# A change to a kernel

A Trainium2 kernel in Tile for eight cores. Each change is traced through the code before it is run; then its result is given, and at the end why.

## The inputs

From the reference program:

~~~python
kernel_name = 'mk_sandwich_d1_jaxref_r4_2db92d'
_drawn_inputs = setup_float32
def setup_float32(seed: int=0):
    np.random.seed(seed)
    _w = jnp.asarray
    def _L0_attn_setup():
        import jax, jax.numpy as jnp
        import numpy as np
        DIM = 256
        EPS = 1e-05
        def _layernorm(x, w, b):
            mu = jnp.mean(x, axis=-1, keepdims=True)
            var = jnp.mean(jnp.square(x - mu), axis=-1, keepdims=True)
            return (x - mu) * jax.lax.rsqrt(var + EPS) * w + b
        key = jax.random.key(0)
        ks = jax.random.split(key, 7)
        C = DIM
        x = jax.random.normal(ks[0], (4, 1024, C), dtype=jnp.float32)
        norm_w = jnp.ones((C,), dtype=jnp.float32)
        norm_b = jnp.zeros((C,), dtype=jnp.float32)
        s = 1.0 / np.sqrt(C)
        qkv_w = jax.random.uniform(ks[1], (3 * C, C), dtype=jnp.float32, minval=-s, maxval=s)
        qkv_b = jax.random.uniform(ks[2], (3 * C,), dtype=jnp.float32, minval=-s, maxval=s)
        proj_w = jax.random.uniform(ks[3], (C, C), dtype=jnp.float32, minval=-s, maxval=s)
        proj_b = jax.random.uniform(ks[4], (C,), dtype=jnp.float32, minval=-s, maxval=s)
        return {'x': x, 'norm_w': norm_w, 'norm_b': norm_b, 'qkv_w': qkv_w, 'qkv_b': qkv_b, 'proj_w': proj_w, 'proj_b': proj_b}
    _L0_attn_in = _L0_attn_setup()
    def _L0_ffn_setup():
        import jax, jax.numpy as jnp
        import numpy as np
        B, M, D = (4, 512, 256)
        N, P = (64, 32)
        key = jax.random.key(0)
        k1, k2, k3, k4 = jax.random.split(key, 4)
        x = jax.random.normal(k1, (B, M, D), dtype=jnp.float32)
        phi = jax.random.normal(k2, (D, N, P), dtype=jnp.float32) * (1.0 / np.sqrt(D))
        W = jax.random.normal(k3, (N, D, D), dtype=jnp.float32) * (1.0 / np.sqrt(D))
        b = jax.random.normal(k4, (N, D), dtype=jnp.float32) * 0.01
        return {'x': x, 'phi': phi, 'W': W, 'b': b}
    _L0_ffn_in = _L0_ffn_setup()
    _d = {'L0_attn_x': _L0_attn_in['x'], 'L0_attn_norm_w': _L0_attn_in['norm_w'], 'L0_attn_norm_b': _L0_attn_in['norm_b'], 'L0_attn_qkv_w': _L0_attn_in['qkv_w'], 'L0_attn_qkv_b': _L0_attn_in['qkv_b'], 'L0_attn_proj_w': _L0_attn_in['proj_w'], 'L0_attn_proj_b': _L0_attn_in['proj_b'], 'L0_ffn_phi': _L0_ffn_in['phi'], 'L0_ffn_W': _L0_ffn_in['W'], 'L0_ffn_b': _L0_ffn_in['b']}
    _x0 = _d['L0_attn_x']
    _d['L0_attn_x'] = jax.random.normal(jax.random.fold_in(jax.random.key(0), 1), (2, 2048, 256), dtype=_x0.dtype)
    del _x0
    return _d
def setup_float32(seed=0):
    import zlib
    import numpy as np
    out = dict(_drawn_inputs(seed))
    spreads = {'L0_attn_norm_w': (1.0, 0.2), 'L0_attn_norm_b': (0.0, 0.1)}
    factors = {'L0_attn_proj_b': 8.0, 'L0_ffn_b': 8.0}
    for name, (base, spread) in spreads.items():
        noise = np.random.default_rng([zlib.crc32(name.encode()), seed]).standard_normal(out[name].shape)
        drawn = base * np.exp(spread * noise) if base else spread * noise
        out[name] = jnp.asarray(drawn.astype(out[name].dtype))
    for name, factor in factors.items():
        out[name] = (out[name] * factor).astype(out[name].dtype)
    return out
def setup_inputs():
    return {k: jnp.asarray(v).astype(jnp.bfloat16) for k, v in setup_float32(0).items()}
~~~

## The kernel

This version passes the check below. Lines that stand in the diff are not repeated here, as marked.

~~~python
from contextlib import ExitStack
from concourse import bass, mybir
from concourse.replica_groups import get_cc_xor_peer_info
GROUPS = [list(range(8))]
EPS = 1e-5
LIMIT = (24.0 / 16.0) ** 2
def input_shard_spec():
    cores = ("core_a", "core_b", "hbm")
    return {
        "L0_attn_x": (None, cores, None),
        "L0_ffn_W": (cores, None, None),
        "L0_ffn_b": (cores, None),
    }
def kernel(tc, ins, outs):
    nc = tc.nc
    bf = mybir.dt.bfloat16
    f32 = mybir.dt.float32
    A = mybir.ActivationFunctionType
    O = mybir.AluOpType
    E = mybir.EngineType
    x_d = ins["L0_attn_x"]
    out = outs[0]
    V, S_, G, P = nc.vector, nc.scalar, nc.gpsimd, nc.tensor
    with ExitStack() as es:
        cp = es.enter_context(tc.sbuf_pool(name="cp", bufs=1))
        wp = es.enter_context(tc.sbuf_pool(name="wp", bufs=2))
        psum = es.enter_context(tc.tile_pool(name="psum", bufs=1, space=bass.MemoryType.PSUM))
        turns = {"a": 0, "b": 0, "y": 0}
        def ps(tag, shape, name, dt=None):
            n = {"a": 2, "b": 3, "y": 1}[tag]
            i = turns[tag] % n
            turns[tag] += 1
            return psum.tile(shape, dt or f32, name=name, tag=f"{tag}{i}")
        def T(name, shape, dt=bf):
            return cp.tile(shape, dt, name=name)
        es.enter_context(tc.manual_schedule(engines={E.PE, E.DVE, E.Activation, E.SP, E.Pool}))
        x = T("x", [128, 4, 256])
        nc.sync.dma_start(out=x[:, 0:2, :], in_=x_d[0].rearrange("(j p) f -> p j f", p=128))
        nc.scalar.dma_start(out=x[:, 2:4, :], in_=x_d[1].rearrange("(j p) f -> p j f", p=128))
        qkv = T("qkv", [128, 6, 256])
        qkv_d = ins["L0_attn_qkv_w"].rearrange("(t p) c -> p t c", p=128)
        w_bc = T("w_bc", [128, 256])
        b_bc = T("b_bc", [128, 256])
        nc.sync.dma_start(out=b_bc[:], in_=ins["L0_attn_norm_b"][:].unsqueeze(0).to_broadcast([128, 256]))
        nc.sync.dma_start(out=qkv[:, 4:6, :], in_=qkv_d[:, 4:6, :])
        nc.sync.dma_start(out=w_bc[:], in_=ins["L0_attn_norm_w"][:].unsqueeze(0).to_broadcast([128, 256]))
        nc.sync.dma_start(out=qkv[:, 0:4, :], in_=qkv_d[:, 0:4, :])
        pw = T("pw", [128, 2, 256])
        nc.sync.dma_start(out=pw[:], in_=ins["L0_attn_proj_w"].rearrange("(t p) c -> p t c", p=128))
        qbias = T("qbias", [128, 6])
        nc.sync.dma_start(out=qbias[:], in_=ins["L0_attn_qkv_b"].rearrange("(t p) -> p t", p=128))
        pbz = T("pbz", [128, 256])
        G.memset(pbz[:], 0.0)
        nc.sync.dma_start(out=pbz[127:128, :], in_=ins["L0_attn_proj_b"][:].unsqueeze(0))
        phi = [T(f"phi{k}", [128, 2048]) for k in range(2)]
        phi_d = ins["L0_ffn_phi"].rearrange("(k p) n q -> p k (n q)", p=128)
        W = [T(f"W{k}", [128, 4, 2, 256]) for k in range(2)]
        W_d = ins["L0_ffn_W"].rearrange("n (k p) e -> p n k e", p=128)
        yb = T("yb", [128, 2, 256])
        zero = T("zero", [128, 512])
        V.memset(zero[:], 0.0)
        epst = T("epst", [128, 1], f32)
        V.memset(epst[:], EPS)
        warm = T("warm", [128, 1], f32)
        S_.activation(warm[:], epst[:], A.Sqrt)
        ident = T("ident", [128, 128])
        nident = T("nident", [128, 128])
        for tile_, val in ((ident, 1.0), (nident, -1.0)):
            G.memset(tile_[:], 0.0)
            G.affine_select(out=tile_[:], in_=tile_[:], pattern=[[-1, 128]], base=0,
                            channel_multiplier=1, compare_op=O.not_equal, fill=val)
        fin = [T(f"fin{t}", [128, 8, 256]) for t in range(4)]
        V.memset(fin[0][:, 1:8, :], 0.0)
# ... lines 74 to 81 stand in the diff
        tall = T("tall", [128, 4, 256])
        sls = [T(f"sls{g}", [128, 8, 256]) for g in range(4)]
        slr = [T(f"slr{g}", [128, 8, 256]) for g in range(4)]
        ysb = [T(f"ysb{q}", [128, 2, 256]) for q in range(2)]
# ... lines 86 to 93 stand in the diff
        def dummy(n):
            wps = ps("y", [128, 512], "wps")
            for i in range(n):
                P.matmul(wps[:], lhsT=zero[:, 0:128], rhs=zero[:], start=i == 0, stop=i == n - 1)
        st = T("st", [128, 4, 6], f32)
        mv = T("mv", [128, 4, 2], f32)
        vv = T("vv", [128, 4], f32)
        rsq = T("rsq", [128, 4], f32)
# ... lines 102 to 123 stand in the diff
                for j in range(2):
# ... lines 125 to 136 stand in the diff
        cb = T("cb", [128, 6], f32)
        s255 = T("s255", [128, 6], f32)
        qw = T("qw", [128, 6, 256])
        wt = T("wt", [128, 6, 256])
        for o in (4, 5, 0, 1, 2, 3):
            G.tensor_tensor(out=junk[:, o, :], in0=qkv[:, o, :], in1=b_bc[:], op=O.mult)
        def cbsum(o):
            S_.activation(junk[:, o, :], junk[:, o, :], A.Identity, accum_out=cb[:, o:o + 1])
        def fold_w(a, b):
            V.tensor_tensor(out=qw[:, a:b, :], in0=qkv[:, a:b, :], in1=w_bc[:].unsqueeze(1).to_broadcast([128, b - a, 256]), op=O.mult)
        def fold_s(a, b):
            V.tensor_copy(out=s255[:, a:b], in_=qw[:, a:b, 255])
        def fold_x(a, b):
            for o in range(a, b):
                V.tensor_scalar(out=wt[:, o, 0:255], in0=qw[:, o, 0:255], scalar1=s255[:, o:o + 1], scalar2=None, op0=O.subtract)
        def col255(a, b):
# ... lines 153 to 195 stand in the diff
            if k == 0:
                V.tensor_tensor(out=g4[b][:], in0=gr[b][:, 0:4, :], in1=gr[b][:, 4:8, :], op=O.add)
            elif k == 1:
                V.tensor_tensor(out=g4[b][:, 0:2, :], in0=g4[b][:, 0:2, :], in1=g4[b][:, 2:4, :], op=O.add)
# ... lines 200 to 370 stand in the diff
            if dc == 0:
                V.tensor_scalar(out=dst, in0=src, scalar1=sg, scalar2=S[:, i:i + 1], op0=O.mult, op1=O.add)
            else:
                S_.activation(dst, src, A.Identity, scale=sg, bias=S[:, i:i + 1])
        def ssend(g):
            inc = cc.remote_dma_broadcast_einops(slr[g][:], sls[g][:], remote_sem=sems[3 + g], rearrange="R p S f -> S p R f")
            cc.wait_inc(sems[3 + g], inc, acquire=[slr[g][:]])
        s4 = [T(f"s4{g}", [128, 4, 256]) for g in range(4)]
        ss = [T(f"ss{g}", [128, 256]) for g in range(4)]
        def slsum(g, k):
            if k == 0:
                V.tensor_tensor(out=s4[g][:], in0=slr[g][:, 0:4, :], in1=slr[g][:, 4:8, :], op=O.add)
            elif k == 1:
                V.tensor_tensor(out=s4[g][:, 0:2, :], in0=s4[g][:, 0:2, :], in1=s4[g][:, 2:4, :], op=O.add)
            else:
                V.tensor_tensor(out=ss[g][:], in0=s4[g][:, 0, :], in1=s4[g][:, 1, :], op=O.add)
        def ymm(q):
            yp = ps("y", [128, 2, 256], "yp")
            for b in range(2):
                for dc in range(2):
                    for i in range(4):
                        g = 2 * q + i // 2
                        h = i % 2
                        c0 = (2 * b + dc) * 64 + h * 32
                        n = 2 * g + h
                        P.matmul(yp[32 * i:32 * i + 32, b, :], lhsT=ss[g][:, c0:c0 + 32], rhs=W[n // 4][:, n % 4, dc, :],
                                 start=dc == 0, stop=dc == 1, tile_position=(0, 32 * i))
            V.tensor_tensor(out=ysb[q][:], in0=yp[:], in1=yb[:, q, :].unsqueeze(1).to_broadcast([128, 2, 256]), op=O.add)
            inc = cc.remote_dma_broadcast_einops(ey[q][:, :, :, 0:256], ysb[q][:], remote_sem=sems[7 + q], repeat="R p b e -> S p R b e")
            cc.wait_inc(sems[7 + q], inc, acquire=[ey[q][:]])
        PT = [T(f"PT{k}", [128, 2, 512]) for k in range(8)]
        def lT(k):
            lp = ps("a", [128, 2, 512], "lp")
            for h in range(2):
                blk = 2 * k + h
                for kc in range(2):
# ... lines 407 to 415 stand in the diff
        ztp = ps("b", [128, 2, 512], "ztp", bf)
        for t in range(4):
            for kc in range(2):
                P.transpose(ztp[:, kc, t * 128:t * 128 + 128], z[t][:, kc * 128:kc * 128 + 128], ident[:])
        V.tensor_copy(out=zT[:], in_=ztp[:])
        order = ((0, 0), (0, 1), (1, 0), (1, 1))
        for g in range(2):
            for bd in order:
                smm(g, *bd)
            ssend(g)
            if g == 0:
                nrow = ps("y", [1, 128], "nrow")
                P.matmul(nrow[:], lhsT=nmax[:], rhs=ident[:], start=True, stop=True)
                ntop = T("ntop", [1, 1], f32)
# ... lines 430 to 447 stand in the diff
        lT(0)
        lT(1)
        ymm(0)
        lT(2)
        lT(3)
        for k in range(3):
            slsum(2, k)
        for k in range(3):
            slsum(3, k)
        lT(4)
        lT(5)
        ymm(1)
        lT(6)
        lT(7)
        unsafe = nc.values_load(flag[0:1, 0:1], engines=[E.PE, E.DVE, E.Activation], min_val=0, max_val=1)
        with tc.If(unsafe > 0):
            for t in range(4):
                lt = [ps("a", [128, 2, 512], "lt") for _ in range(2)]
                mx = wp.tile([128, 2], f32, name="mx")
                nmx = wp.tile([128, 1], f32, name="nmx")
                et = wp.tile([128, 2048], bf, name="et")
                for h in range(2):
                    for i in range(2):
                        c = (2 * h + i) * 512
                        for kc in range(2):
                            P.matmul(lt[h][:, i, :], lhsT=zT[:, kc, t * 128:t * 128 + 128], rhs=phi[kc][:, c:c + 512], start=kc == 0, stop=kc == 1)
                    V.tensor_reduce(out=mx[:, h:h + 1], in_=lt[h][:].rearrange("p i f -> p (i f)"), op=O.max, axis=mybir.AxisListType.X)
                V.tensor_tensor(out=nmx[:], in0=mx[:, 0:1], in1=mx[:, 1:2], op=O.max)
                V.tensor_scalar(out=nmx[:], in0=nmx[:], scalar1=-1.0, scalar2=None, op0=O.mult)
                for h in range(2):
                    S_.activation(et[:, h * 1024:h * 1024 + 1024], lt[h][:].rearrange("p i f -> p (i f)"), A.Exp, bias=nmx[:])
                for h in range(2):
                    tr = ps("b", [128, 4, 2, 128], "tr", bf)
                    for k in range(4):
                        for q in range(2):
                            c = (8 * h + 2 * k + q) * 128
                            P.transpose(tr[:, k, q, :], et[:, c:c + 128], ident[:])
# ... lines 485 to 493 stand in the diff
                fps[t] = ps("b" if t < 3 else "y", [128, 257], "fp")
            for k in range(8):
                P.matmul(fps[t][:], lhsT=PT[k][:, q, t * 128:t * 128 + 128], rhs=ey[q][:, k, t // 2, 0:257],
                         start=q == 0 and k == 0, stop=q == 1 and k == 7)
        st3 = [T(f"st3{t}", [128, 6], f32) for t in range(4)]
        mv3 = [T(f"mv3{t}", [128, 2], f32) for t in range(4)]
        ss3 = [T(f"ss3{t}", [128, 1], f32) for t in range(4)]
        sd3 = [T(f"sd3{t}", [128, 1], f32) for t in range(4)]
        r4 = [T(f"r4{t}", [128, 1], f32) for t in range(4)]
        fc = [T(f"fc{t}", [128, 256]) for t in range(4)]
        def norm(t):
            fp = fps[t]
            S_.activation(ss3[t][:], fp[:, 256:257], A.Square, scale=EPS ** 0.5)
            V.bn_stats(out=st3[t][:], in_=fp[:, 0:256])
            V.bn_aggr(out=mv3[t][:], in_=st3[t][:])
            S_.activation(sd3[t][:], mv3[t][:, 1:2], A.Sqrt, bias=ss3[t][:])
            V.tensor_scalar(out=fc[t][:], in0=fp[:, 0:256], scalar1=mv3[t][:, 0:1], scalar2=None, op0=O.subtract)
            V.reciprocal(out=r4[t][:], in_=sd3[t][:])
        def deliver(t):
            b, j = divmod(t, 2)
            V.scalar_tensor_tensor(out=fin[t][:, 0, :], in0=fc[t][:], scalar=r4[t][:], in1=x1[t][:], op0=O.mult, op1=O.add)
            masks = {}
            for arm in tc.SwitchCoreId([E.Pool], n=128):
                r = arm.logical % 8
                if r:
                    to = get_cc_xor_peer_info(arm.logical, r, node_id_4=arm.node_id_4)
                    cc.remote_dma(fin[t][:, r, :], fin[t][:, 0, :], remote_sem=sems[9 + t], pid=to.peer_pid,
                                  routing_id=to.peer_routing_id, dma_engine_mask=to.peer_dma_mask)
                else:
                    total = 0
                    for k in range(1, 8):
                        frm = get_cc_xor_peer_info(arm.logical + k, k, node_id_4=arm.node_id_4)
                        total += frm.peer_dma_mask.bit_count()
                    cc.wait_inc(sems[9 + t], total, acquire=[fin[t][:, 1:8, :]])
            nc.sync.dma_start(out=out[b].rearrange("(r j p) e -> j p r e", r=8, j=2)[j], in_=fin[t][:])
        for t, q in ((0, 0), (1, 0), (0, 1), (1, 1), (2, 0), (2, 1), (3, 0), (3, 1)):
            omm(t, q)
        for t in range(4):
            norm(t)
            deliver(t)
~~~

## The check

Each version is built for the chip and then run in the instruction-level simulator with its race detector on. The run must end, and the outputs must be finite and agree with the reference within bounds. A version can fail by a data race, a semaphore race, a deadlock, NaN or inf, wrong values, a read of memory that it has not written, or a refusal by the build. The simulator fills memory that was never written with NaN and refuses most reads of bytes that still belong to an earlier tile. Tile gives a tile its slot at its first write; tiles of one tag take their slots in the order in which the code first writes them, while other ready work may be reordered; a deadlock over slots is found when the kernel is built. The race detector takes semaphore waits and drains, with what follows from them, as order. Queue order serves between TensorE's matmuls and transposes, except in the row-tile case below; on another engine it does not order a compute instruction's write after an earlier compute instruction's read, whatever the distance. It also counts as data races, when nothing orders them, two engines on one PSUM bank and 32-partition quadrant, reads included; two matmuls from different row tiles of one tiling mode into one bank and quadrant; and two Pool instructions in which different Q7 cores both read or both write the same 16 partitions, the cores being counted from each operand's start partition. A wait on an engine's compute instruction covers its earlier compute instructions. Most reads of SBUF or PSUM bytes last written under another tensor's name are refused, padding included.

## Change 1, to the kernel above

~~~diff
--- before.py
+++ after.py
@@ -74,8 +74,6 @@
         V.memset(fin[1][:, 1:8, :], 0.0)
         ones = T("ones", [128, 1])
         V.memset(ones[:], 1.0)
-        mhalf = T("mhalf", [128, 2], f32)
-        V.memset(mhalf[:], -0.5)
         gs = [T(f"gs{b}", [128, 8, 64]) for b in range(2)]
         gr = [T(f"gr{b}", [128, 8, 64]) for b in range(2)]
         tsb = T("tsb", [64, 256])
@@ -86,8 +84,6 @@
         ey = [T(f"ey{q}", [128, 8, 2, 258]) for q in range(2)]
         for q in range(2):
             G.memset(ey[q][:, :, :, 256:258], 1.0)
-        for t in range(2, 4):
-            G.memset(fin[t][:, 1:8, :], 0.0)
         so = [g[:] for g in gr] + [tall[:]] + [s[:] for s in slr] + [e[:] for e in ey] + [f[:] for f in fin]
         cc = es.enter_context(tc.collective(replica_groups=GROUPS, shared_outs=so, sems=13))
         sems = cc.sems
@@ -102,22 +98,29 @@
         xm = [T(f"xm{t}", [128, 256]) for t in range(4)]
         ru = [T(f"ru{t}", [128, 256]) for t in range(4)]
         dummy(9)
+        nmx = T("nmx", [128, 4], f32)
+        for t in range(4):
+            V.bn_stats(out=st[:, t, :], in_=x[:, t, :])
+        for t in range(4):
+            V.bn_aggr(out=mv[:, t, :], in_=st[:, t, :])
+        V.tensor_scalar(out=vv[:], in0=mv[:, :, 1], scalar1=1.0 + EPS, scalar2=EPS * EPS, op0=O.mult, op1=O.add)
+        V.tensor_scalar(out=nmx[:], in0=mv[:, :, 0], scalar1=-1.0, scalar2=None, op0=O.mult)
+        V.reciprocal(out=rsq[:], in_=vv[:])
+        for t in range(4):
+            S_.activation(xm[t][:, 255:256], vv[:, t:t + 1], A.Sqrt)
+        def center(t):
+            V.tensor_scalar(out=xm[t][:, 0:255], in0=x[:, t, 0:255], scalar1=mv[:, t, 0:1], scalar2=None, op0=O.subtract)
+        center(0)
+        center(1)
+        S_.activation(ru[0][:], xm[0][:], A.Identity, scale=rsq[:, 0:1])
+        V.tensor_scalar(out=ru[1][:], in0=xm[1][:], scalar1=rsq[:, 1:2], scalar2=None, op0=O.mult)
+        center(2)
+        center(3)
+        S_.activation(ru[2][:], xm[2][:], A.Identity, scale=rsq[:, 2:3])
+        V.tensor_scalar(out=ru[3][:], in0=xm[3][:], scalar1=rsq[:, 3:4], scalar2=None, op0=O.mult)
         gp = []
         for h in range(2):
-            p = slice(2 * h, 2 * h + 2)
             tt = (2 * h, 2 * h + 1)
-            for t in tt:
-                V.bn_stats(out=st[:, t, :], in_=x[:, t, :])
-            for t in tt:
-                V.bn_aggr(out=mv[:, t, :], in_=st[:, t, :])
-            V.tensor_scalar(out=vv[:, p], in0=mv[:, p, 1], scalar1=1.0 + EPS, scalar2=EPS * EPS, op0=O.mult, op1=O.add)
-            V.reciprocal(out=rsq[:, p], in_=vv[:, p])
-            for t in tt[::-1]:
-                S_.activation(xm[t][:, 255:256], vv[:, t:t + 1], A.Sqrt)
-            for t in tt:
-                V.tensor_scalar(out=xm[t][:, 0:255], in0=x[:, t, 0:255], scalar1=mv[:, t, 0:1], scalar2=None, op0=O.subtract)
-            V.tensor_scalar(out=ru[tt[1]][:], in0=xm[tt[1]][:], scalar1=rsq[:, tt[1]:tt[1] + 1], scalar2=None, op0=O.mult)
-            S_.activation(ru[tt[0]][:], xm[tt[0]][:], A.Identity, scale=rsq[:, tt[0]:tt[0] + 1])
             g_ = ps("a", [128, 2, 256], "gp")
             gp.append(g_)
             for kc in range(2):
@@ -125,12 +128,8 @@
                     P.matmul(g_[:, kc, :], lhsT=xm[tt[j]][:, kc * 128:kc * 128 + 128], rhs=ru[tt[j]][:],
                              start=j == 0, stop=j == 1)
         def gs_evac(b):
-            o_ = gs[b][:].rearrange("p s (k j) -> p k s j", k=4)
-            i_ = gp[b][:].rearrange("p k (c s j) -> p (k c) s j", c=2, s=8)
-            if b == 0:
-                S_.copy(out=o_, in_=i_)
-            else:
-                V.tensor_copy(out=o_, in_=i_)
+            S_.copy(out=gs[b][:].rearrange("p s (k j) -> p k s j", k=4),
+                    in_=gp[b][:].rearrange("p k (c s j) -> p (k c) s j", c=2, s=8))
             inc = cc.remote_dma_broadcast_einops(gr[b][:], gs[b][:], remote_sem=sems[b], rearrange="R p S f -> S p R f")
             cc.wait_inc(sems[b], inc, acquire=[gr[b][:]])
         junk = T("junk", [128, 6, 256])
@@ -153,43 +152,16 @@
             V.tensor_tensor(out=wt[:, a:b, 255], in0=cb[:, a:b], in1=qbias[:, a:b], op=O.add)
         ve = T("ve", [128, 4], f32)
         rho = T("rho", [128, 4], f32)
+        rq = T("rq", [128, 4], f32)
         evv = T("evv", [128, 4], f32)
         diag = [T(f"diag{t}", [128, 128]) for t in range(4)]
-        fold_w(4, 6)
-        fold_s(4, 6)
-        V.tensor_scalar(out=ve[:], in0=mv[:, :, 1], scalar1=EPS, scalar2=None, op0=O.add)
-        gs_evac(0)
-        gs_evac(1)
-        V.reciprocal(out=ve[:], in_=ve[:])
-        V.tensor_scalar(out=evv[:], in0=vv[:], scalar1=EPS, scalar2=None, op0=O.mult)
-        fold_x(4, 6)
-        V.tensor_tensor(out=ve[:], in0=ve[:], in1=vv[:], op=O.mult)
-        cbsum(4)
-        cbsum(5)
+        xc = [T(f"xc{t}", [128, 256]) for t in range(4)]
         pwT = T("pwT", [128, 2, 256])
+        xmT = T("xmT", [128, 2, 512])
+        Am = T("Am", [128, 2, 256])
+        Qm = T("Qm", [128, 2, 256])
         ptp = ps("b", [128, 2, 256], "ptp", bf)
-        for oc in range(2):
-            for ec in range(2):
-                P.transpose(ptp[:, oc, ec * 128:ec * 128 + 128], pw[:, ec, oc * 128:oc * 128 + 128], ident[:])
-        S_.copy(out=pwT[:], in_=ptp[:])
-        col255(4, 6)
         utp = ps("b", [128, 2, 512], "utp", bf)
-        xmT = T("xmT", [128, 2, 512])
-        for kc in range(2):
-            for t in range(4):
-                P.transpose(utp[:, kc, t * 128:t * 128 + 128], xm[t][:, kc * 128:kc * 128 + 128], ident[:])
-        qp = ps("b", [128, 2, 256], "qp")
-        Qm = T("Qm", [128, 2, 256])
-        for ic in range(2):
-            for oc in range(2):
-                P.matmul(qp[:, ic, :], lhsT=wt[:, 4 + oc, ic * 128:ic * 128 + 128], rhs=pwT[:, oc, :],
-                         start=oc == 0, stop=oc == 1)
-        S_.copy(out=Qm[:], in_=qp[:])
-        S_.activation(rho[:], ve[:], A.Sqrt)
-        nc.sync.dma_start(out=phi[0][:], in_=phi_d[:, 0, :])
-        V.tensor_copy(out=phi[1][0:1, 0:1], in_=gs[1][0:1, 0, 0:1])
-        nc.sync.dma_start(out=phi[1][:], in_=phi_d[:, 1, :])
-        fold_w(0, 4)
         gsum = T("gsum", [128, 2, 2, 32])
         g4 = [T(f"g4{b}", [128, 4, 64]) for b in range(2)]
         def gtree(b, k):
@@ -200,171 +172,238 @@
             else:
                 V.tensor_tensor(out=gsum[:, :, b, :], in0=g4[b][:, 0, :].rearrange("p (k j) -> p k j", k=2),
                                 in1=g4[b][:, 1, :].rearrange("p (k j) -> p k j", k=2), op=O.add)
+        for oc in range(2):
+            for ec in range(2):
+                P.transpose(ptp[:, oc, ec * 128:ec * 128 + 128], pw[:, ec, oc * 128:oc * 128 + 128], ident[:])
+        for kc in range(2):
+            for t in range(4):
+                P.transpose(utp[:, kc, t * 128:t * 128 + 128], xm[t][:, kc * 128:kc * 128 + 128], ident[:])
+        fold_w(4, 6)
+        V.tensor_scalar(out=ve[:], in0=mv[:, :, 1], scalar1=EPS, scalar2=None, op0=O.add)
+        fold_s(4, 6)
+        V.reciprocal(out=rq[:], in_=ve[:])
+        gs_evac(0)
+        gs_evac(1)
+        fold_x(4, 6)
+        cbsum(4)
+        cbsum(5)
+        V.tensor_copy(out=pwT[:], in_=ptp[:])
+        V.tensor_tensor(out=rq[:], in0=rq[:], in1=vv[:], op=O.mult)
+        col255(4, 6)
+        qp = ps("b", [128, 2, 256], "qp")
+        for ic in range(2):
+            for oc in range(2):
+                P.matmul(qp[:, ic, :], lhsT=wt[:, 4 + oc, ic * 128:ic * 128 + 128], rhs=pwT[:, oc, :],
+                         start=oc == 0, stop=oc == 1)
+        for kc in range(2):
+            S_.copy(out=xmT[:, kc, :], in_=utp[:, kc, :])
+        S_.activation(rho[:], rq[:], A.Sqrt)
+        S_.copy(out=Qm[:], in_=qp[:])
+        nc.sync.dma_start(out=phi[0][:], in_=phi_d[:, 0, :])
+        V.tensor_copy(out=phi[1][0:1, 0:1], in_=gs[1][0:1, 0, 0:1])
+        nc.sync.dma_start(out=phi[1][:], in_=phi_d[:, 1, :])
+        fold_w(0, 4)
         gtree(0, 0)
         fold_s(0, 4)
         gtree(0, 1)
         fold_x(0, 1)
         gtree(0, 2)
-        fold_x(1, 4)
+        gtree(1, 0)
+        fold_x(1, 2)
+        gtree(1, 1)
+        fold_x(2, 3)
+        gtree(1, 2)
+        fold_x(3, 4)
         for o in range(4):
             cbsum(o)
-        dummy(9)
+        dummy(8)
         tp = ps("b", [64, 256], "tp")
-        for k in range(3):
-            gtree(1, k)
         for kc in range(2):
             P.matmul(tp[:], lhsT=gsum[:, kc].rearrange("p b j -> p (b j)"), rhs=Qm[:, kc, :], start=kc == 0, stop=kc == 1)
-        col255(0, 4)
         V.tensor_copy(out=tsb[:], in_=tp[:])
-        ap_ = ps("b", [128, 2, 256], "ap")
-        Am = T("Am", [128, 2, 256])
-        for ic in range(2):
-            for oc in range(2):
-                P.matmul(ap_[:, ic, :], lhsT=wt[:, oc, ic * 128:ic * 128 + 128], rhs=wt[:, 2 + oc, :],
-                         start=oc == 0, stop=oc == 1)
-        S_.copy(out=xmT[:], in_=utp[:])
-        S_.mul(out=Am[:], in_=ap_[:], mul=1.0 / 16.0)
-        rps = [ps("a", [128, 512], f"rp{j}") for j in range(2)]
-        Rm = [T(f"Rm{j}", [128, 512]) for j in range(2)]
-        def rmm(jc):
-            for ic in range(2):
-                P.matmul(rps[jc][:], lhsT=Am[:, ic, jc * 128:jc * 128 + 128], rhs=xmT[:, ic, :], start=ic == 0, stop=ic == 1)
-        rmm(0)
-        rmm(1)
-        for t in range(4):
-            G.tensor_tensor(out=diag[t][:], in0=ident[:], in1=rho[:, t:t + 1].to_broadcast([128, 128]), op=O.mult)
         inc = 0
         for i in range(4):
             inc += cc.remote_dma_broadcast_einops(tall[:, i, :], tsb[16 * i:16 * i + 16, :], remote_sem=sems[2],
                                                   repeat="R p e -> S (R p) e")
         cc.wait_inc(sems[2], inc, acquire=[tall[:]])
+        col255(0, 4)
+        V.tensor_scalar(out=evv[:], in0=vv[:], scalar1=EPS, scalar2=None, op0=O.mult)
+        dummy(2)
+        ap_ = ps("b", [128, 2, 256], "ap")
+        for ic in range(2):
+            for oc in range(2):
+                P.matmul(ap_[:, ic, :], lhsT=wt[:, oc, ic * 128:ic * 128 + 128], rhs=wt[:, 2 + oc, :],
+                         start=oc == 0, stop=oc == 1)
+        S_.mul(out=Am[:], in_=ap_[:], mul=1.0 / 16.0)
+        for t in range(4):
+            V.tensor_scalar(out=xc[t][:], in0=x[:, t, :], scalar1=mv[:, t, 0:1], scalar2=None, op0=O.subtract)
+        for t in range(4):
+            G.tensor_tensor(out=diag[t][:], in0=ident[:], in1=rho[:, t:t + 1].to_broadcast([128, 128]), op=O.mult)
+        sqp = [T(f"sqp{k}", [128, 2048]) for k in range(2)]
+        for h in range(2):
+            c = slice(512 * h, 512 * h + 512)
+            G.tensor_tensor(out=sqp[1][:, c], in0=phi[1][:, c], in1=phi[1][:, c], op=O.mult)
+        for t in range(2, 4):
+            G.memset(fin[t][:, 1:8, :], 0.0)
+        dummy(2)
+        rps = [ps("b", [128, 512], f"rp{j}") for j in range(2)]
+        Rm = [T(f"Rm{j}", [128, 512]) for j in range(2)]
+        for jc in range(2):
+            for ic in range(2):
+                P.matmul(rps[jc][:], lhsT=Am[:, ic, jc * 128:jc * 128 + 128], rhs=xmT[:, ic, :], start=ic == 0, stop=ic == 1)
+        V.tensor_copy(out=Rm[1][:], in_=rps[1][:])
         S_.copy(out=Rm[0][:], in_=rps[0][:])
-        V.tensor_copy(out=Rm[1][:], in_=rps[1][:])
         for k in range(2):
             V.tensor_copy(out=W[k][0:1, 0, 0, 0:1], in_=tsb[0:1, 0:1])
             nc.sync.dma_start(out=W[k][:], in_=W_d[:, 4 * k:4 * k + 4])
         for i in range(4):
             nc.sync.dma_start(out=yb[32 * i:32 * i + 32, :, :],
                               in_=ins["L0_ffn_b"][i::4, :].unsqueeze(0).to_broadcast([32, 2, 256]))
-        S_.activation(warm[:], epst[:], A.Exp)
-        sqp = [T(f"sqp{k}", [128, 2048]) for k in range(2)]
-        S_.activation(sqp[0][:], phi[0][:], A.Square)
-        S_.activation(sqp[1][:, 1024:2048], phi[1][:, 1024:2048], A.Square)
-        for h in range(2):
-            c = slice(512 * h, 512 * h + 512)
-            G.tensor_tensor(out=sqp[1][:, c], in0=phi[1][:, c], in1=phi[1][:, c], op=O.mult)
+        def pair(ap, j):
+            return ap.rearrange("p (b j) -> p j b", j=2)[:, j]
         x1 = [T(f"x1{t}", [128, 256]) for t in range(4)]
         z = [T(f"z{t}", [128, 256]) for t in range(4)]
+        ac = [T(f"ac{t}", [128, 256]) for t in range(4)]
+        junk3 = [T(f"junk3{b}", [128, 256]) for b in range(2)]
         st2 = [T(f"st2{t}", [128, 6], f32) for t in range(4)]
         mv2 = [T(f"mv2{j}", [128, 2, 2], f32) for j in range(2)]
-        v2 = [T(f"v2{j}", [128, 2], f32) for j in range(2)]
-        r2 = [T(f"r2{j}", [128, 2], f32) for j in range(2)]
-        v3 = [T(f"v3{t}", [128, 1], f32) for t in range(4)]
-        r3 = [T(f"r3{t}", [128, 1], f32) for t in range(4)]
-        mr2 = [T(f"mr2{j}", [128, 2], f32) for j in range(2)]
-        m3 = [T(f"m3{j}", [128, 2], f32) for j in range(2)]
-        sq3 = [T(f"sq3{t}", [128, 1], f32) for t in range(4)]
-        junk3 = [T(f"junk3{b}", [128, 256]) for b in range(2)]
+        small = {n: [T(f"{n}{j}", [128, 2], f32) for j in range(2)]
+                 for n in ("v2", "rc2", "r2", "nma", "ma2", "e1", "e2", "q", "qq", "lo", "sq3", "dv", "v3", "sd3", "r3", "r23")}
+        v2, rc2, r2, nma, ma2, e1, e2, q_, qq, lo, sq3, dv, v3, sdx, r3, r23 = small.values()
+        dg3 = [T(f"dg3{t}", [128, 128]) for t in range(4)]
+        dg23 = [T(f"dg23{t}", [128, 128]) for t in range(4)]
         zT = T("zT", [128, 2, 512])
         zd = [T(f"zd{j}", [128, 2, 128]) for j in range(2)]
-        ops = {}
+        ops, sps = {}, {}
+        def fixed(o_, t, more):
+            tok = slice(t * 128, t * 128 + 128)
+            P.matmul(o_, lhsT=diag[t][:], rhs=x[:, t, :], start=True, stop=False)
+            P.matmul(o_, lhsT=xmT[:, 1, tok], rhs=pbz[:], start=False, stop=False)
+            if more:
+                P.matmul(o_, lhsT=ident[:], rhs=x[:, t, :], start=False, stop=False)
+        def attn(o_, t):
+            tok = slice(t * 128, t * 128 + 128)
+            for kc in range(2):
+                P.matmul(o_, lhsT=Rm[kc][:, tok], rhs=tall[:, 2 * (t // 2) + kc, :], start=False, stop=kc == 1)
+        order4 = (0, 2, 1, 3)
         for j in range(2):
             op_ = ps("a", [128, 2, 512], "op")
             for b in range(2):
+                ops[2 * b + j] = op_[:, b, 0:256]
+                fixed(ops[2 * b + j], 2 * b + j, False)
+        for t in order4:
+            sp_ = ps("b" if t != 2 else "y", [128, 256], "sp_")
+            sps[t] = sp_[:]
+            fixed(sps[t], t, True)
+        for t in (0, 2):
+            attn(ops[t], t)
+        for t in (0, 2):
+            attn(sps[t], t)
+        for t in (1, 3):
+            attn(ops[t], t)
+        for t in (1, 3):
+            attn(sps[t], t)
+        def stats2(j, b):
+            V.bn_stats(out=st2[2 * b + j][:], in_=ops[2 * b + j])
+        def sums(j):
+            for b in range(2):
                 t = 2 * b + j
-                tok = slice(t * 128, t * 128 + 128)
-                o_ = op_[:, b, 0:256]
-                ops[t] = o_
-                P.matmul(o_, lhsT=diag[t][:], rhs=x[:, t, :], start=True, stop=False)
-                P.matmul(o_, lhsT=xmT[:, 1, tok], rhs=pbz[:], start=False, stop=False)
-        for j in range(2):
-            for b in range(2):
-                t = 2 * b + j
-                tok = slice(t * 128, t * 128 + 128)
-                for kc in range(2):
-                    P.matmul(ops[t], lhsT=Rm[kc][:, tok], rhs=tall[:, 2 * b + kc, :], start=False, stop=kc == 1)
-        def pair(ap, j):
-            return ap.rearrange("p (b j) -> p j b", j=2)[:, j]
-        for j in range(2):
-            for b in range(2):
-                V.bn_stats(out=st2[2 * b + j][:], in_=ops[2 * b + j])
+                S_.activation(junk3[b][:], sps[t], A.Square, bias=nmx[:, t:t + 1], accum_out=sq3[j][:, b:b + 1])
+        def var2(j):
             for b in range(2):
                 V.bn_aggr(out=mv2[j][:, b, :], in_=st2[2 * b + j][:])
-            V.tensor_tensor(out=v2[j][:], in0=mv2[j][:, :, 1], in1=pair(evv[:], j), op=O.add)
-            G.tensor_tensor(out=r2[j][:], in0=v2[j][:], in1=mhalf[:], op=O.pow)
-        def x1_mm(j, b):
+            va, ma = mv2[j][:, :, 1], mv2[j][:, :, 0]
+            V.tensor_scalar(out=nma[j][:], in0=ma, scalar1=-1.0, scalar2=None, op0=O.mult)
+            V.tensor_tensor(out=v2[j][:], in0=va, in1=pair(evv[:], j), op=O.add)
+            V.tensor_tensor(out=ma2[j][:], in0=ma, in1=ma, op=O.mult)
+            V.tensor_tensor(out=e1[j][:], in0=va, in1=pair(mv[:, :, 1], j), op=O.add)
+            V.reciprocal(out=rc2[j][:], in_=v2[j][:])
+            S_.activation(r2[j][:], rc2[j][:], A.Sqrt)
+            V.tensor_tensor(out=e2[j][:], in0=e1[j][:], in1=ma2[j][:], op=O.add)
+            V.tensor_tensor(out=q_[j][:], in0=va, in1=rc2[j][:], op=O.mult)
+        def centered(j, b):
             t = 2 * b + j
-            V.scalar_tensor_tensor(out=x1[t][:], in0=ops[t], scalar=r2[j][:, b:b + 1], in1=x[:, t, :], op0=O.mult, op1=O.add)
-        def sq(j, b):
-            t = 2 * b + j
-            S_.activation(junk3[b][:], x1[t][:], A.Square, scale=-1.0, bias=m3[j][:, b:b + 1], accum_out=sq3[t][:])
-        def ln3_var(j, b):
-            t = 2 * b + j
-            V.tensor_scalar(out=v3[t][:], in0=sq3[t][:], scalar1=1.0 / 256.0, scalar2=EPS, op0=O.mult, op1=O.add)
-            G.tensor_tensor(out=r3[t][:], in0=v3[t][:], in1=mhalf[:, 0:1], op=O.pow)
-        def z_mm(j, b):
-            t = 2 * b + j
-            V.tensor_scalar(out=z[t][:], in0=x1[t][:], scalar1=m3[j][:, b:b + 1], scalar2=r3[t][:], op0=O.subtract, op1=O.mult)
+            if b == 0:
+                V.tensor_scalar(out=ac[t][:], in0=ops[t], scalar1=mv2[j][:, b, 0:1], scalar2=None, op0=O.subtract)
+            else:
+                S_.activation(ac[t][:], ops[t], A.Identity, bias=nma[j][:, b:b + 1])
+        def var3(j):
+            for b in range(2):
+                c = slice(b, b + 1)
+                V.scalar_tensor_tensor(out=dv[j][:, c], in0=sq3[j][:, c], scalar=1.0 / 256.0, in1=e2[j][:, c], op0=O.mult, op1=O.subtract)
+            V.tensor_tensor(out=qq[j][:], in0=q_[j][:], in1=pair(ve[:], j), op=O.add)
+            V.tensor_scalar(out=lo[j][:], in0=qq[j][:], scalar1=-1.0, scalar2=EPS, op0=O.mult, op1=O.add)
+            for b in range(2):
+                c = slice(b, b + 1)
+                V.scalar_tensor_tensor(out=v3[j][:, c], in0=dv[j][:, c], scalar=r2[j][:, c], in1=lo[j][:, c], op0=O.mult, op1=O.max)
+            for b in range(2):
+                c = slice(b, b + 1)
+                S_.activation(sdx[j][:, c], v3[j][:, c], A.Sqrt, bias=qq[j][:, c])
+        def rstd3(j):
+            V.reciprocal(out=r3[j][:], in_=sdx[j][:])
+            for b in range(2):
+                V.tensor_scalar(out=dg3[2 * b + j][:], in0=(ident, nident)[b][:], scalar1=r3[j][:, b:b + 1], scalar2=None, op0=O.mult)
+            V.tensor_tensor(out=r23[j][:], in0=r2[j][:], in1=r3[j][:], op=O.mult)
+            for b in range(2):
+                V.tensor_scalar(out=dg23[2 * b + j][:], in0=(ident, nident)[b][:], scalar1=r23[j][:, b:b + 1], scalar2=None, op0=O.mult)
         def zdiff(j):
             zdp = ps("b", [128, 2, 128], "zdp")
             for kc in range(2):
                 c = slice(kc * 128, kc * 128 + 128)
-                P.matmul(zdp[:, kc, :], lhsT=z[j][:, c], rhs=ident[:], start=True, stop=False)
-                P.matmul(zdp[:, kc, :], lhsT=z[2 + j][:, c], rhs=nident[:], start=False, stop=True)
-            return zdp
-        for j in range(2):
-            V.tensor_tensor(out=mr2[j][:], in0=mv2[j][:, :, 0], in1=r2[j][:], op=O.mult)
-            x1_mm(j, 0)
-            V.tensor_tensor(out=m3[j][:], in0=mr2[j][:], in1=pair(mv[:, :, 0], j), op=O.add)
-            sq(j, 0)
-            if j == 1:
-                ln3_var(0, 0)
-            x1_mm(j, 1)
-            sq(j, 1)
-        dummy(12)
-        nrm = ps("b", [128, 16], "nrm")
-        for blk in range(16):
-            for k in range(2):
-                P.matmul(nrm[:, blk:blk + 1], lhsT=sqp[k][:, blk * 128:blk * 128 + 128], rhs=ones[:], start=k == 0, stop=k == 1)
-        dummy(3)
-        ln3_var(0, 1)
-        z_mm(0, 0)
-        ln3_var(1, 0)
-        z_mm(0, 1)
-        ln3_var(1, 1)
-        nmax = T("nmax", [128, 1])
-        V.tensor_reduce(out=nmax[:], in_=nrm[:], op=O.max, axis=mybir.AxisListType.X)
-        zdp0 = zdiff(0)
-        V.tensor_copy(out=zd[0][:], in_=zdp0[:])
-        z_mm(1, 0)
-        z_mm(1, 1)
+                for i, (a_, d_) in enumerate(((xc, dg3), (ac, dg23))):
+                    for b in range(2):
+                        P.matmul(zdp[:, kc, :], lhsT=a_[2 * b + j][:, c], rhs=d_[2 * b + j][:], start=i + b == 0, stop=i + b == 2)
+            V.tensor_copy(out=zd[j][:], in_=zdp[:])
+        def x1_mm(t):
+            b, j = divmod(t, 2)
+            V.scalar_tensor_tensor(out=x1[t][:], in0=ac[t][:], scalar=r2[j][:, b:b + 1], in1=x[:, t, :], op0=O.mult, op1=O.add)
+        def z_mm(t):
+            b, j = divmod(t, 2)
+            V.tensor_scalar(out=z[t][:], in0=x1[t][:], scalar1=mv[:, t, 0:1], scalar2=r3[j][:, b:b + 1], op0=O.subtract, op1=O.mult)
+        S_.activation(sqp[0][:], phi[0][:], A.Square)
+        stats2(0, 0)
+        stats2(0, 1)
+        sums(0)
+        var2(0)
+        centered(0, 0)
+        centered(0, 1)
+        var3(0)
+        stats2(1, 0)
+        sums(1)
+        rstd3(0)
+        stats2(1, 1)
+        var2(1)
+        dummy(8)
+        zdiff(0)
+        centered(1, 0)
+        centered(1, 1)
+        var3(1)
+        S_.activation(sqp[1][:, 1024:2048], phi[1][:, 1024:2048], A.Square)
+        x1_mm(0)
+        rstd3(1)
+        S_.activation(warm[:], epst[:], A.Exp)
         phv = [p_[:].rearrange("p (s g f) -> p g s f", s=8, g=4) for p_ in phi]
-        ths = {}
-        dps = {}
-        sp = ps("b", [128, 4], "sp")
         S = T("S", [128, 4], f32)
         def colsum():
+            sp = ps("b", [128, 4], "sp")
             for b in range(2):
                 for dc in range(2):
                     for j in range(2):
                         P.matmul(sp[:, 2 * b + dc:2 * b + dc + 1], lhsT=z[2 * b + j][:, dc * 128:dc * 128 + 128], rhs=ones[:],
                                  start=j == 0, stop=j == 1)
             V.tensor_scalar(out=S[:], in0=sp[:], scalar1=0.5, scalar2=None, op0=O.mult)
-        def dmm(g, j):
-            if j == 0:
-                dps[g] = ps("a", [128, 2, 512], "dp")
-            dp = dps[g]
-            for kc in range(2):
-                P.matmul(dp[:, j, :], lhsT=zd[j][:, kc, :], rhs=phv[kc][:, g], start=kc == 0, stop=kc == 1)
-            if j == 1:
-                th = wp.tile([128, 2, 512], bf, name="th")
-                S_.activation(th[:], dp[:], A.Tanh, scale=0.5)
-                ths[g] = th
+        th = [[T(f"th{j}{h}", [128, 2, 512]) for h in range(2)] for j in range(2)]
+        def dmm(h, j):
+            dp = ps("a", [128, 2, 512], "dp")
+            for i in range(2):
+                for kc in range(2):
+                    P.matmul(dp[:, i, :], lhsT=zd[j][:, kc, :], rhs=phv[kc][:, 2 * h + i], start=kc == 0, stop=kc == 1)
+            S_.activation(th[j][h][:], dp[:], A.Tanh, scale=0.5)
         def smm(g, b, dc):
             i = 2 * b + dc
             slp = ps("b", [128, 512], "slp")
             for j in range(2):
-                P.matmul(slp[:], lhsT=z[2 * b + j][:, dc * 128:dc * 128 + 128], rhs=ths[g][:, j, :], start=j == 0, stop=j == 1)
+                P.matmul(slp[:], lhsT=z[2 * b + j][:, dc * 128:dc * 128 + 128], rhs=th[j][g // 2][:, g % 2, :], start=j == 0, stop=j == 1)
             dst = sls[g][:, :, i * 64:i * 64 + 64]
             src = slp[:].rearrange("p (s f) -> p s f", s=8)
             sg = 0.5 if b == 0 else -0.5
@@ -407,9 +446,18 @@
                     P.matmul(lp[:, h, :], lhsT=phi[kc][:, blk * 128:blk * 128 + 128], rhs=zT[:, kc, :], start=kc == 0, stop=kc == 1)
             S_.activation(PT[k][:], lp[:], A.Exp)
         dmm(0, 0)
-        zdp1 = zdiff(1)
         dmm(1, 0)
-        V.tensor_copy(out=zd[1][:], in_=zdp1[:])
+        zdiff(1)
+        nrm = ps("b", [128, 16], "nrm")
+        for blk in range(16):
+            for k in range(2):
+                P.matmul(nrm[:, blk:blk + 1], lhsT=sqp[k][:, blk * 128:blk * 128 + 128], rhs=ones[:], start=k == 0, stop=k == 1)
+        for t in (2, 1, 3):
+            x1_mm(t)
+        for t in range(4):
+            z_mm(t)
+        nmax = T("nmax", [128, 1])
+        V.tensor_reduce(out=nmax[:], in_=nrm[:], op=O.max, axis=mybir.AxisListType.X)
         dmm(0, 1)
         dmm(1, 1)
         colsum()
@@ -430,18 +478,20 @@
                 flag = T("flag", [1, 1], mybir.dt.int32)
                 V.tensor_reduce(out=ntop[:], in_=nrow[:], op=O.max, axis=mybir.AxisListType.X)
                 V.tensor_scalar(out=flag[:], in0=ntop[:], scalar1=LIMIT, scalar2=None, op0=O.is_gt)
-            dmm(g + 2, 0)
-            dmm(g + 2, 1)
-        slsum(0, 0)
+        for t in range(2, 4):
+            V.tensor_copy(out=fin[t][0:1, 0, 0:1], in_=fin[t][0:1, 1, 0:1])
         smm(2, 0, 0)
-        slsum(0, 1)
         smm(2, 0, 1)
         smm(2, 1, 0)
-        slsum(0, 2)
+        slsum(0, 0)
         smm(2, 1, 1)
         ssend(2)
-        for bd in order:
-            smm(3, *bd)
+        smm(3, 0, 0)
+        slsum(0, 1)
+        smm(3, 0, 1)
+        smm(3, 1, 0)
+        slsum(0, 2)
+        smm(3, 1, 1)
         ssend(3)
         for k in range(3):
             slsum(1, k)
@@ -485,9 +535,6 @@
                     for k in range(4):
                         V.tensor_copy(out=PT[4 * h + k][:, :, t * 128:t * 128 + 128], in_=tr[:, k])
         S_.activation(warm[:], epst[:], A.Sqrt)
-        for t in range(4):
-            b, j = divmod(t, 2)
-            V.tensor_scalar(out=x1[t][:], in0=x1[t][:], scalar1=mr2[j][:, b:b + 1], scalar2=None, op0=O.subtract)
         fps = {}
         def omm(t, q):
             if q == 0:
~~~

### Trace

1. The diff in order.
- `mhalf` goes. The Pool memsets of `fin[2]` and `fin[3]` move from before `tc.collective` to after the `diag` products.
- First layernorm: all four tiles at once, with a new `nmx` (minus mean).
- `gs_evac`: both copies on ACT. `ve` keeps var+EPS, a new `rq` takes the quotient, and a new `xc` holds centred x.
- `rps` moves from tag a to tag b. `tall`'s send comes earlier.
- Attention: extra sums `sps` (tags b, b, b, y). The third layernorm's variance is rebuilt from them. `zdiff` uses diagonal matmuls.
- `th` becomes four permanent tiles. `dmm` is regrouped. Two one-element DVE copies on `fin[2]` and `fin[3]` appear. The late subtraction on `x1` goes.

2. PSUM slots. Tag a is two slots of two banks, b three of one, y one: 8 banks. The b turns are ptp 0 (b0), utp 1 (b1), qp 2 (b2), tp 3 (b0), ap_ 4 (b1), rp0 5 (b2), rp1 6 (b0), sps[0] 7 (b1), sps[1] 8 (b2), sps[3] 9 (b0), zdp0 10 (b1), zdp1 11 (b2), nrm 12 (b0), colsum's sp 13 (b1), then ztp and slp. Does any wait for a reader that stands behind it?
- tp needs the `pwT` copy on DVE, written earlier. ap_ needs the two `xmT` copies. rp0 needs `Qm`, and rp1 needs the `tsb` copy.
- sps[0], [1], [3] need `Am` and the two `Rm` copies. zdp0 needs `sums(0)`. zdp1 and nrm need `sums(1)`. sp needs `zd[0]`'s copy.
- y: sps[2] is read in `sums(0)`, before `dummy(8)`.
- a: gp0, gp1, op0, op1, then dp. The first dp waits for `centered(0, ...)`, the second for `centered(1, ...)`, both written before. Every release lies earlier in the code, so no cycle.

3. Accumulation groups. `ops` sits in `op_[:, b, 0:256]`, so each b has its own 2 KiB bank. Each sps has a bank too. The Trainium skill's PSUM page says a second `first_mm` in a bank and quadrant clears an open group's bits; here eight groups are open over eight banks, so none share. In `zdiff`, `start=i + b == 0` holds only at (0,0) and `stop=i + b == 2` only at (1,1); kc=0 is closed before kc=1 starts in the same bank.

4. Engines on one bank: `centered` has DVE read ops[j] and ACT ops[2+j], different banks. ACT's read of ops[2+j] needs `nma`, made by DVE after its `bn_stats` there. sps is read by ACT alone, after the PE's stop. Closed.

5. Is the new variance the old one? `sps` is ops + x through `ident`. `sq3` = sum (ops + x - mu)^2 = 256(va + ma^2 + varx + 2cov). `e2` = va + varx + ma^2, so `dv` = 2cov. `qq` = va*rc2 + varx + EPS. `v3` = max(dv*r2, EPS - qq), and the root takes v3 + qq, which is var + EPS with a floor of EPS. No NaN from a negative root.

6. x1 formerly was ops*r2 + x, later minus ma*r2. Now `ac` = ops - ma and x1 = ac*r2 + x, so the removed subtraction is already in. z subtracted m3 = ma*r2 + mu; now only mu remains, `scalar1=mv[:, t, 0:1]`. `zdiff` forms xc*r3 + ac*r2*r3 with `nident` for b=1: z0 - z2, as before. `rho` = sqrt(vv/(var+EPS)) still, through `rq`; `ve` is left as var+EPS, which `qq` wants.

7. `small.values()` against the names: v2, rc2, r2, nma, ma2, e1, e2, q, qq, lo, sq3, dv, v3, sd3, r3, r23 match the sixteen targets, with sd3 in `sdx`.

8. A name clash: `small` makes "sd30" and "sd31" as [128,2]; later `T(f"sd3{t}", [128, 1], f32)` makes the same names in `cp` with bufs=1. They share one slot, sized to the larger. The first tile's last read is `rstd3`'s reciprocal. The second's first write is in `norm`, far later, and it reads only the column it wrote. So no deadlock and no stale read. Similarly `nmx` is rebound to a wp tile under `tc.If`, but `sums` has run by then.

9. `fin[2]`, `fin[3]` memset after the collective opens: can a peer's delivery land before the memset? A peer reaches `deliver(2)` only after `omm` has read `ey`, so after this core's `ymm` sends. `V.tensor_copy(out=fin[t][0:1, 0, 0:1], in_=fin[t][0:1, 1, 0:1])` makes DVE wait for the Pool memset. DVE's later write of `ysb` feeds the sends, and a wait on that instruction covers the earlier copy. The peer waits for the full increment. Hence memset, copy, `ysb`, send, remote write is an ordered chain, and the copy's own read is covered too. Like `gr` and `slr`, fin[2] now enters `so` unwritten. The closing line is that copy.

10. `th`: dmm(h, j) fills index i from g = 2h+i; `smm` reads `th[j][g // 2][:, g % 2, :]`. For g=0: th[j][0][:,0]; g=3: th[j][1][:,1]. All four dmm come before the first smm. sqp[1]: Pool writes 0:1024, ACT 1024:2048, both before `nrm`. z[0..3] are written before `colsum`.

11. Removed waits: mhalf's only readers were the Pool pows, gone as well. All `slsum(0, k)` and `slsum(1, k)` calls remain. Operands: DVE takes one PSUM tensor at most, Pool none; the new DVE pairs start at partition 0.

12. Space: growth is about 10 KiB (xc 2, ac 2, dg 2, th 4 net). The printed tiles sum to roughly 187 KiB, plus some 75 small tiles, at most about 9 KiB at 128 bytes each: near 196 of 208 KiB.

13. Weighing: no fault is found. The riskiest new access is Pool's memset of `fin[2:4]` inside the collective, closed by the one-element DVE copy before the `ysb` writes. The reused "sd3" names come second, closed by the late first write. The forecast is a pass, with residual doubt about unseen builder checks on shared buffers.

Verdict before the run: it passes the check (chance of passing: 77 in 100).

### Result

The version passed the check.

## Why change 1 passed

A near version failed with a data race:

~~~text
concourse.bass_interp.WorkerRaceCondition: Worker process crashed during simulation: 1 (exit code 1)
Worker 1 raised bass_rust.RaceCondition: Multi-core race on fin2_145: prior op issued by core 0, current op issued by core 4 (detected on core 0)
WRITE(fin2_145) without proper synchronization with prior op WRITE(fin2_145) which is core 0 Pool instruction #25, but this WRITE is only synchronized with core 0 Pool instructions through #24.
Prior Instruction I-360 :  PL Memset out=[dt.bfloat16@fin2_145_set+256:[[2048, 128], [1, 1792]]] mode=Const constant=0  update:S[Pool_88]++1 layer=timed_kernel
[cut]
~~~

From that version to this one:

~~~diff
--- before.py
+++ after.py
@@ -479,4 +479,6 @@
                 V.tensor_reduce(out=ntop[:], in_=nrow[:], op=O.max, axis=mybir.AxisListType.X)
                 V.tensor_scalar(out=flag[:], in0=ntop[:], scalar1=LIMIT, scalar2=None, op0=O.is_gt)
+        for t in range(2, 4):
+            V.tensor_copy(out=fin[t][0:1, 0, 0:1], in_=fin[t][0:1, 1, 0:1])
         smm(2, 0, 0)
         smm(2, 0, 1)
~~~

The easiest break is the moved block `G.memset(fin[t][:, 1:8, :], 0.0)`. It now runs after `tc.collective` is open, on bytes that peers later fill through `cc.remote_dma(fin[t][:, r, :], ...)`. Before the change these memsets stood ahead of the collective and ahead of Pool work whose results feed the later sends.

In the near version nothing after the memsets read their bytes before peers could write. The message says that core 4's write into `fin2_145` was synchronized with core 0's Pool instructions "only" through #24, while the memset is #25. Likely #24 is the last `sqp[1]` product, which `nrm` consumes.

The differing lines, `V.tensor_copy(out=fin[t][0:1, 0, 0:1], in_=fin[t][0:1, 1, 0:1])`, read one memset element per tile, so DVE waits for Pool. Later DVE writes feed this core's sends: `ysb[q]` in `ymm` goes into the peers' `ey[q]`. A peer's `omm` reads `ey` before its `deliver(t)`. A wait on an engine's compute instruction covers its earlier compute instructions (the check's rule), so memset and copy precede the remote write. The message names `fin2` only; `fin[3]` has the same shape, and its race alone is not run. The simulator's pass does not settle the chip.

The trace in hindsight. The forecast was right. Step 9 decided it: it asked whether a peer's delivery can land before the memset and closed that with the `ysb` sends and the one-element copy, whose absence raced in the near version. Recounts agree: the b turns run from 0 to 13 as listed, eight groups lie over eight banks, `small` has sixteen names, and growth is 2 + 2 + 2 + 4 = 10 KiB. The pass settles the doubt left over builder checks on shared buffers, and the reused `sd3` names of step 8, where one shared slot was an assumption about the pool. The verdict rested on printed lines.

To carry over. When an initialising memset of a buffer that peers write is moved past the opening of the collective, look for a later instruction that waits on that memset and itself precedes a send the peers must receive before they write.
